# A change to a kernel

A Trainium2 kernel in Tile. Each change is traced through the code before it is run; then its result is given, and at the end why.

## The inputs

The reference program's inputs, by name, type and shape:

~~~text
x: float32 [16, 256, 320]
ctx_2048: float32 [16, 256, 512]
fside_S_0: float32 [256]
L0_xattn_Wq: float32 [320, 320]
L0_xattn_Wk: float32 [512, 320]
L0_xattn_Wv: float32 [512, 320]
L0_xattn_Wk_ip: float32 [512, 320]
L0_xattn_Wv_ip: float32 [512, 320]
L0_xattn_Wout: float32 [320, 320]
L0_xattn_bout: float32 [320]
L1_xattn_W_q: float32 [320, 320]
L1_xattn_W_k: float32 [512, 320]
L1_xattn_W_v: float32 [512, 320]
L1_xattn_W_k_ip: float32 [512, 320]
L1_xattn_W_v_ip: float32 [512, 320]
L1_xattn_W_out: float32 [320, 320]
L1_xattn_b_out: float32 [320]
~~~

## The kernel

This version passes the check below. Parts that the changes do not touch are left out, as marked.

~~~python
# ... lines 1 to 4 stand in the diff
from concourse import mybir
from concourse.masks import make_identity
# ... lines 7 to 13 stand in the diff
PSUM = bass.MemoryType.PSUM
DRAM = bass.MemoryType.DRAM
B = 16
S = 256
H = 20
HP = 24
D = 16
CP = 384
E = 512
T0 = 77
NIP = 4
BI = B * NIP
T1 = S - NIP
DUP = S // 2 - NIP
SCALE = 0.25
EPS2 = 1e-24
NG = H // 4
# ... lines 31 to 45 stand in the diff
    tc: tile.TileContext,
    xT_d: bass.AP,
    cT_d: bass.AP,
# ... lines 49 to 70 left out
):
    nc = tc.nc
    f = lambda ap: ap.bitcast(F32)
# ... lines 74 to 96 stand in the diff
    def buf(tag, shape, dtype=F32, bufs=1, name=None):
        if tag in ("wB", "wD", "vr"):
            return sb.tile(shape, dtype, tag=tag, name=name or tag, bufs=bufs)
        size = 1
        for d in shape[1:]:
            size *= d
        if tag not in slots:
            slots[tag] = [0, dtype] + [const_tile([128, max(size, words.get(tag, 0))], f"{tag}_{i}", dtype) for i in range(bufs)]
        n, kind, *ring = slots[tag]
        assert kind == dtype and len(ring) == bufs, tag
        slots[tag][0] += 1
        t = ring[n % bufs][: shape[0], :size]
        names = "abcd"[: len(shape) - 1]
        if len(names) > 1:
            t = t.rearrange(f"p ({' '.join(names)}) -> p {' '.join(names)}", **dict(zip(names, shape[1:])))
        return t
    def const_tile(shape, tag, dtype=F32):
        return const.tile(shape, dtype, tag=tag, name=tag)
    kd = [dram.tile([B // 2, 3, CP, 2, S], F32, name="kd0"), dram.tile([B, 3, CP, 1, S], F32, name="kd1")]
    vipd = dram.tile([BI, CP], F32, name="vipd")
    x1d = dram.tile([B, CP, S], F32, name="x1d")
# ... lines 118 to 121 left out
    tmask = const_tile([128, 7], "tmask")
# ... lines 123 to 126 left out
    def weights(w_d, tag, half=None):
        rows, n = w_d.shape
        kt = rows // 128
# ... lines 130 to 157 left out
    def prod(out, lhs, rhs, kt):
        terms = [(k, a, b) for k in range(kt) for a, b in ((0, 0), (0, 1), (1, 0))]
        first = last = None
        for i, (k, a, b) in enumerate(terms):
            last = mm(out, lhs(a, k), rhs(b, k), start=i == 0, stop=i == len(terms) - 1)
            first = first or last
        return first, last
    def context(b, n):
        tiles = []
        for k in range(0, 4, 3 - n):
            raw = buf("raw", [128, 512], bufs=SIZES["RAW"], name="craw")
            src = cT_d[:, b * S : (b + n) * S].rearrange("(k p) t -> p k t", p=128)
# ... lines 170 to 179 left out
    qs = [const_tile([128, 4, S], f"qs{i}", FR) for i in range(SIZES["NR"])]
    ks = [const_tile([128, 4, S], f"ks{i}", FR) for i in range(SIZES["NR"])]
# ... lines 182 to 189 left out
    V0W, V1W = 17, 21
    vr = [buf("vr", [128, 3, H * V0W + 16], bufs=2) for i in range(2)]
    vcols = lambda v, w: v[:, :, : H * w].rearrange("p t (h e) -> p t h e", e=w)
    for v in vr:
        nc.gpsimd.memset(v, 0.0)
        for t in range(2):
            nc.vector.tensor_scalar_add(
                vcols(v, V0W)[:, t, :, 16], vcols(v, V0W)[:, t, :, 16], tmask[:, t : t + 1]
            )
        nc.vector.memset(vcols(v, V0W)[:, 2, :, 16], 1.0)
    wq = [weights(wq0_d, "wE", tmask[:, 3:4])]
    wv0 = weights(wv0_d, "wC")
    wvi0 = weights_by_row(wvi0_d, 320)
    wo = [weights(wo0_d, "wF", tmask[:, 4:5])]
    mk = const_tile([128, 8], "mk")
    dma(mk, mk_d)
    bo = const_tile([128, 2, 3], "bo")
    dma(bo[:, 0, :], bo0_d)
# ... lines 208 to 214 stand in the diff
    rn = const_tile([128, BI], "rn")
    cipn = buf("raw", [128, 512], bufs=SIZES["RAW"], name="cipn")[:BI]
    dma(cipn, cip_d)
    sq = buf("raw", [128, 512], bufs=SIZES["RAW"], name="sq")[:BI]
    nc.vector.tensor_mul(sq, cipn, cipn)
    nrm = buf("mx", [128, 1], bufs=2, name="nrm")[:BI]
    nc.vector.tensor_reduce(nrm, sq, axis=AX.X, op=ALU.add)
    nc.scalar.activation(nrm, nrm, AF.Sqrt)
    nc.vector.tensor_scalar_max(nrm, nrm, 1e-12)
    nc.vector.reciprocal(nrm, nrm)
# ... lines 225 to 231 stand in the diff
    bmask = const_tile([128, CP], "bmask")
    dma(bmask, bmask_d)
    kmask = const_tile([128, 3, 32], "kmask")
    dma(kmask, kmask_d.rearrange("(m p) c -> p m c", p=128))
    def keys_out(d, m, kst):
        rows = slice(m * 128, (m + 1) * 128)
        for r, s in ((slice(0, 2), 0), (slice(2, 3), 1)):
            n = r.stop - r.start
            dma(
                d[r, rows].rearrange("r p b t -> p r (b t)"),
# ... lines 242 to 249 stand in the diff
        for m in range(3):
# ... lines 251 to 269 stand in the diff
            )
# ... lines 271 to 281 stand in the diff
        nc.scalar.activation(M[:, 0, T0:], src, AF.Copy, scale=0.5)
        nc.vector.scalar_tensor_tensor(M[:, 1, T0:], src, 0.5, f(M[:, 0, T0:]), op0=ALU.mult, op1=ALU.subtract)
        yield 1300
# ... lines 285 to 301 stand in the diff
        w1["k"] = weights(wk1_d, "wA")
        yield 100
        w1["v"] = weights(wv1_d, "wC")
        yield 100
        wvi1 = weights_by_column(wvi1_d)
# ... lines 307 to 313 stand in the diff
        ind1 = buf("ind", [2, 2, S], FR)
        nc.scalar.activation(ind1, ident[:2, :2].unsqueeze(2).to_broadcast([2, 2, S]), AF.Copy, scale=-1.0)
        w1["ind"] = ind1
        dma(vipd, vip)
        for i in range(2):
            v = buf("wD", [128, 2, 640], bufs=2, name="v1t")
            nc.gpsimd.memset(v, 0.0)
            nc.vector.memset(vcols(v, V1W)[:, 0, :, 16], 1.0)
            nc.vector.tensor_scalar_add(vcols(v, V1W)[:, 1, :, 16], vcols(v, V1W)[:, 1, :, 16], tmask[:, 2:3])
# ... lines 323 to 380 stand in the diff
                nc.vector.tensor_mul(vc[:, 0, :, 17:21], ip, rnb)
                nc.scalar.copy(G[:, 0, :], g[:, 0:128])
                nc.scalar.copy(G[:, 1, 4:], g[:, 128:T1])
                nc.vector.tensor_sub(G[:, 4, :], g[:, 0:128], f(G[:, 0, :]))
            else:
                tm = tmask[:, 2:3]
                nc.vector.scalar_tensor_tensor(vc[:, 1, :, 17:21], ip, tm, rnb, op0=ALU.mult, op1=ALU.mult)
                nc.scalar.activation(G[:, 2, :], g[:, 0:128], AF.Copy, scale=tm)
                nc.scalar.activation(G[:, 3, 4:], g[:, 128:T1], AF.Copy, scale=tm)
                nc.vector.scalar_tensor_tensor(
                    G[:, 5, :], g[:, 0:128], tm, f(G[:, 2, :]), op0=ALU.mult, op1=ALU.subtract
                )
                nc.vector.tensor_scalar_mul(G[:, 5, :], f(G[:, 5, :]), 2.0)
                nc.vector.scalar_tensor_tensor(
                    G[:, 6, 4:], g[:, 128:T1], tm, f(G[:, 3, 4:]), op0=ALU.mult, op1=ALU.subtract
                )
# ... lines 397 to 403 stand in the diff
                kb[:, s],
                f(kip[:, s, :, 4 * b : 4 * b + 4]).unsqueeze(2).to_broadcast([128, 3, 32, NIP]),
                kmask.unsqueeze(3).to_broadcast([128, 3, 32, NIP]),
            )
        return kb.rearrange("p s m c n -> p s m (c n)")
    def blocks1(b):
        vb = buf("vb", [128, CP])
# ... lines 411 to 418 stand in the diff
            hl[:, 2], f(hl[:, 2]), neg, src[:, 2], op0=ALU.mult, op1=ALU.add
        )
        return hl
# ... lines 422 to 428 stand in the diff
            yield 900
    def queries(l, a):
        qh = buf("q", [128, 2, 3, S], FR)
        def evac(m, pp):
            nc.scalar.copy(qh[:, 0, m], pp)
            nc.vector.tensor_sub(qh[:, 1, m], pp, f(qh[:, 0, m]))
        yield from project(l, wq[l], a, evac)
        qd = dram.tile([3, CP, S], F32, tag=f"qd{l}", name=f"qd{l}", bufs=2)
        for r, s in ((0, 0), (1, 1), (2, 0)):
            dma(qd[r].rearrange("(m p) t -> p m t", p=128), qh[:, s])
# ... lines 439 to 460 stand in the diff
                    both = kt[:, k].rearrange("p s n -> p (s n)")
                    mm(sf[:, : 2 * NT], qt(h), both, start=k + h == 0, stop=k + h == 3)
            sp = buf("sp", [128, T0], bufs=2)
            nc.scalar.copy(sp, sf[:, NT : NT + T0])
            nc.vector.tensor_add(sp, sp, sf[:, :T0])
            mx = buf("mx", [128, 1], bufs=2)
            nc.vector.tensor_reduce(mx, sp, axis=AX.X, op=ALU.max)
            nc.vector.tensor_scalar_mul(mx, mx, -SCALE)
            tp = buf("tp", [128, T0], bufs=2)
            zs = buf("zs", [128, 1], bufs=2)
            nc.scalar.activation(tp, sp, AF.Exp, bias=mx, scale=SCALE, accum_out=zs)
            nc.vector.reciprocal(zs, zs)
# ... lines 473 to 479 stand in the diff
        nc.scalar.copy(tph[:, 0], tpp[:T0, :S])
# ... lines 481 to 539 stand in the diff
        nc.scalar.copy(mt, mp[:8, :S])
# ... lines 541 to 600 stand in the diff
        nc.vector.reciprocal(rz, nt[:, :, :, 16])
        nc.vector.tensor_mul(rz[:, 1], rz[:, 1], mk)
        tmp = buf("tmp", [128, 2, 8, 16], bufs=2)
        nc.vector.tensor_mul(tmp, nt[:, :, :, 0:16], rz.unsqueeze(3).to_broadcast([128, 2, 8, 16]))
# ... lines 605 to 620 stand in the diff
                y[:, m], pp, bo[:, l, m : m + 1], resid[:, m], op0=ALU.add, op1=ALU.add
# ... lines 622 to 698 stand in the diff
        rz = buf("rz", [128, 2, 8], bufs=2)[:, 0]
        nc.vector.reciprocal(rz, na[:, :, 16])
        nc.vector.tensor_mul(
            hn[:, g // 2, :, g % 2], na[:, :, 0:16], rz.unsqueeze(2).to_broadcast([128, 8, 16])
# ... lines 703 to 831 stand in the diff
    "wq1", "wk1", "wki1", "wv1", "wvi1", "wo1", "bo1",
    "ind0", "tmask", "bmask", "kmask",
]
def _layout(np, inputs):
    a = {k: np.asarray(v) for k, v in inputs.items()}
    x, c = a["x"], a["ctx_2048"]
    def cols_dh(w):
        w = w.reshape(w.shape[0], H, D).transpose(0, 2, 1)
        return np.pad(w, ((0, 0), (0, 0), (0, HP - H))).reshape(w.shape[0], CP)
    def twice(w, axis):
        return np.concatenate([w, np.take(w, range(256, 320), axis)], axis)
# ... lines 843 to 850 left out
    o = {
# ... lines 852 to 855 left out
        "mk": np.tile(a["fside_S_0"].reshape(8, 32).T, (4, 1)),
# ... lines 857 to 879 left out
def kernel(**inputs):
# ... lines 881 to 885 left out
    for name, a in zip(_ORDER, _layout(_np, inputs)):
        arrays[f"in_{name}_dram"] = a
        args.append(nc.dram_tensor(f"in_{name}_dram", a.shape, F32, kind="ExternalInput").ap())
    args.append(nc.dram_tensor("out_0_dram", (B, CP, S), F32, kind="ExternalOutput").ap())
# ... lines 890 to 894 left out
~~~

## The check

Each version is built for the chip and then run in the instruction-level simulator with its race detector on. The run must end, and the outputs must be finite and agree with the reference within bounds. A version can fail by a data race, a semaphore race, a deadlock, NaN or inf, wrong values, a read of memory that it has not written, or a refusal by the build. The simulator fills memory that was never written with NaN and refuses most reads of bytes that still belong to an earlier tile. Tile gives a tile its slot at its first write; tiles of one tag take their slots in the order in which the code first writes them, while other ready work may be reordered; a deadlock over slots is found when the kernel is built. The race detector takes semaphore waits and drains, with what follows from them, as order. Queue order serves between TensorE's matmuls and transposes, except in the row-tile case below; on another engine it does not order a compute instruction's write after an earlier compute instruction's read, whatever the distance. It also counts as data races, when nothing orders them, two engines on one PSUM bank and 32-partition quadrant, reads included; two matmuls from different row tiles of one tiling mode into one bank and quadrant; and two Pool instructions in which different Q7 cores both read or both write the same 16 partitions, the cores being counted from each operand's start partition. A wait on an engine's compute instruction covers its earlier compute instructions. Most reads of SBUF or PSUM bytes last written under another tensor's name are refused, padding included.

## Change 1, to the kernel above

~~~diff
--- before.py
+++ after.py
@@ -1,4 +1,3 @@
-import heapq
 from contextlib import ExitStack
 import concourse.bass as bass
 import concourse.tile as tile
@@ -7,7 +6,6 @@
 from concourse._compat import with_exitstack
 F32 = mybir.dt.float32
 FR = mybir.dt.float32r
-I32 = mybir.dt.int32
 AF = mybir.ActivationFunctionType
 ALU = mybir.AluOpType
 AX = mybir.AxisListType
@@ -31,15 +29,11 @@
 KS0 = 127
 KS1 = 50
 XROW = 48
-SPANS = dict(
-    k0=(-1.591, -1.107), m0t=(-0.704, -0.489), v0=(-1.092, -0.493), o0=(-1.428, -0.546), m0=(-0.199, -0.009),
-    h0=(0, 1.06), c0=(0.191, 0.732), w1=(-1.253, -1.219), w2=(-0.65, -0.64), w3=(-0.127, 0.246),
-    w4=(1.408, 1.454), k1=(-1.027, -0.632), t1=(-0.428, -0.053), n1=(0.198, 0.787), o1=(-1.002, -0.387),
-    m1=(-0.456, -0.267), h1=(0.03, 1.195), c1=(0.223, 0.634),
-)
-SIZES = dict(RAW=3, KST=2, NP=4, VP=1, NR=3, LAG=0.498, GAP=1936, CTA=2, CTB=2, WB=4, HL=2, NP1=4, M=2)
-BANKS = {"Y": 1, "T": 2, "P": 1, "G": 1, "I": 1}
-TAGS = {"F": "Y", "Y": "Y", "H": "G", "G0": "G", "G1": "I", "M0": "I", "M1": "P"}
+SIZES = dict(RAW=3, KST=2, NP=4, NR=3, CTA=2, CTB=2, WB=4, M=2)
+NS = B * NG
+RATE = (3900, 3500)
+PINNED = {mybir.EngineType.PE}
+BANKS = {"T": 2, "P": 1, "X": 3}
 @with_exitstack
 def xattn2(
     ctx: ExitStack,
@@ -74,23 +68,12 @@
     mm = nc.tensor.matmul
     def dma(out, in_):
         nc.sync.dma_start(*(f(ap) if ap.dtype == FR else ap for ap in (out, in_)))
-    def after(late, early):
-        tc.add_manual_dep(
-            late.ins,
-            early.ins.name,
-            mybir.DependencyInfo(mybir.DependencyClass.NoSync, mybir.DependencyReason.DATA),
-            reason="order in a bank",
-        )
     const = ctx.enter_context(tc.tile_pool(name="const", bufs=1))
     dram = ctx.enter_context(tc.tile_pool(name="dram", bufs=1, space=DRAM))
     ps = ctx.enter_context(tc.tile_pool(name="ps", bufs=2, space=PSUM))
     sb = ctx.enter_context(tc.tile_pool(name="sb", bufs=2))
-    turn = {}
-    def bank(use):
-        tags = TAGS.get(use, use)
-        n = turn[use] = turn.get(use, -1) + 1
-        t = tags[n % len(tags)]
-        return ps.tile([128, 512], F32, tag=t, name=use, bufs=BANKS[t])
+    def bank(tag="X"):
+        return ps.tile([128, 512], F32, tag=tag, name=tag, bufs=BANKS[tag])
     def scores():
         return ps.tile([128, 1024], F32, tag="S", name="S", bufs=1).rearrange("p (h t) -> p h t", h=4)
     words, slots = {"ctb": 1024, "cta": 1024, "raw": 512, "kb": 768, "si": 256, "mt": S, "mx": 1}, {}
@@ -208,7 +191,9 @@
     dma(bo[:, 1, :], bo1_d)
     zone = const_tile([128, 32], "zone")
     nc.vector.memset(zone, 0.0)
-    nc.vector.memset(zone[:, 21:22], 4.0)
+    nc.vector.memset(zone[:, 21:22], 1.0)
+    mhalf = const_tile([128, NG * 8], "mhalf")
+    nc.vector.memset(mhalf, -0.5)
     pip = const_tile([128, 8, 32], "pip")
     nc.gpsimd.memset(pip, 0.0)
     hsn = const_tile([128, 3, 8, 2, 16], "hsn")
@@ -225,7 +210,7 @@
     dg = buf("raw", [128, 512], bufs=SIZES["RAW"], name="dg")[:BI]
     nc.vector.memset(dg[:, BI : BI + 128], 1.0)
     nc.vector.tensor_scalar_mul(dg[:, :BI], ident[:BI, :BI], nrm)
-    rp = bank("G1")
+    rp = bank()
     mm(rp[:, :BI], dg[:, BI : BI + 128], dg[:, :BI], start=True, stop=True)
     nc.vector.tensor_copy(rn, rp[:, :BI])
     kip = const_tile([128, 2, 3, BI], "kip", FR)
@@ -242,8 +227,6 @@
                 kst[:, s].rearrange("p b t -> p (b t)").unsqueeze(1).to_broadcast([128, n, kst.shape[2] * S]),
             )
     def keys0(c):
-        if c:
-            get("v0", 2 * c - 1), get("m0t", 2 * c - 1)
         if c not in ct0:
             ct0[c] = context(2 * c, 2)
         ct = ct0[c]
@@ -251,19 +234,16 @@
             ms = slice(m * 128, (m + 1) * 128)
             kst = buf("kst", [128, 2, 2, S], FR, bufs=SIZES["KST"])
             for w, lo, hi, a, z in ((wk0, 0, 96, 0, T0), (wki0, T0 - 1, S, T0, S)):
-                kp = bank("F")[:, : 2 * (hi - lo)].rearrange("p (b t) -> p b t", b=2)
+                kp = bank()[:, : 2 * (hi - lo)].rearrange("p (b t) -> p b t", b=2)
                 prod(kp, lambda s, k: w(s, k, ms), lambda s, k: ct(s, k)[:, :, lo:hi], 4)
                 halves(kst[:, 0, :, a:z], kst[:, 1, :, a:z], kp[:, :, a - lo : z - lo])
                 yield 2000
             keys_out(kd[0][c], m, kst)
     def values0_(b):
-        get("k0", b // 2)
-        if b >= 2:
-            get("h0", b - 2)
         ct, i = ct0[b // 2], b % 2
         V = vr[b % 2]
         for t, w, lo, sc in ((0, wv0, 0, tmask[:, 0:1]), (1, wvi0, 0, tmask[:, 1:2]), (2, wvi0, 128, 1.0)):
-            vp = bank("F")[:, :320]
+            vp = bank()[:, :320]
             prod(vp, lambda s, k: ct(s, k)[:, i, lo : lo + 128], lambda s, k: w(s, k), 4)
             nc.scalar.activation(
                 vcols(V, V0W)[:, t, :, 0:16], vp.rearrange("p (h d) -> p h d", d=D), AF.Copy, scale=sc
@@ -271,11 +251,10 @@
             yield 1600
         return V
     def tokens0(b):
-        get("k0", b // 2)
         ct, i = ct0[b // 2], b % 2
         M = buf("M", [T0, 2, S], FR, bufs=SIZES["M"])
         nc.gpsimd.memset(f(M[:, :, :T0]), 0.0)
-        gp = bank("F")
+        gp = bank()
         lo = 64
         prod(gp[:T0, : S - lo], lambda s, k: ct(s, k)[:, i, :T0], lambda s, k: ct(s, k)[:, i, lo:S], 4)
         src = gp[:T0, T0 - lo : S - lo]
@@ -285,17 +264,13 @@
         return M
     w1, v1t, gmt = {}, [], []
     def weights1():
-        for c in range(B // 2):
-            get("k0", c)
-        for b in range(B):
-            get("v0", b), get("m0t", b)
         cip = buf("ctb", [128, 2, 4, BI], FR, bufs=SIZES["CTB"], name="cip")
         raw = buf("raw", [128, 4, BI], bufs=SIZES["RAW"], name="cipT")
         dma(raw, cipT_d.rearrange("(k p) n -> p k n", p=128))
         halves(cip[:, 0], cip[:, 1], raw)
         wki1 = weights_by_column(wki1_d)
         for m in range(3):
-            kp = bank("F")[:, :BI]
+            kp = bank()[:, :BI]
             prod(kp, lambda s, k: wki1(s, k, slice(m * 128, m * 128 + 128)), lambda s, k: cip[:, s, k], 4)
             halves(kip[:, 0, m], kip[:, 1, m], kp)
             yield 2000
@@ -307,7 +282,7 @@
         vip = buf("raw", [128, 512], bufs=SIZES["RAW"], name="vip")[:BI, :CP]
         for m in range(3):
             ms = slice(m * 128, m * 128 + 128)
-            vp = bank("F")[:BI, :128]
+            vp = bank()[:BI, :128]
             prod(vp, lambda s, k: cip[:, s, k], lambda s, k: wvi1(s, k, ms), 4)
             nc.vector.tensor_copy(vip[:, ms], vp)
             yield 500
@@ -323,58 +298,45 @@
             v1t.append(v)
         yield 100
     def weights2():
-        for b in range(B):
-            get("o0", b)
         wq.append(weights(wq1_d, "wE", tmask[:, 3:4]))
         return
         yield
     def weights4():
-        for b in range(B):
-            get("c0", b)
         wo.append(weights(wo1_d, "wF", tmask[:, 4:5]))
         return
         yield
     def weights3():
-        for b in range(B):
-            get("h0", b)
-        for i in range(2):
-            gm = buf("vr", [128, 3 * (H * V0W + 16)], FR, bufs=2, name="gm")
-            gm = gm[:, : 7 * 128].rearrange("p (g n) -> p g n", n=128)
-            nc.gpsimd.memset(f(gm), 0.0)
-            gmt.append(gm)
+        gm = buf("vr", [128, 3 * (H * V0W + 16)], FR, bufs=2, name="gm")
+        gm = gm[:, : 7 * 128].rearrange("p (g n) -> p g n", n=128)
+        nc.gpsimd.memset(f(gm), 0.0)
+        gmt.append(gm)
         return
         yield
     ct1 = {}
     def keys1(b):
-        get("w1")
-        if b:
-            get("t1", b - 1)
         ct = ct1[b] = context(b, 1)
         for m in range(3):
             ms = slice(m * 128, (m + 1) * 128)
             kst = buf("kst", [128, 2, 2, S], FR, bufs=SIZES["KST"]).rearrange("p s b t -> p (s b t)")
             kst = kst[:, : 2 * S].rearrange("p (s b t) -> p s b t", s=2, b=1)
-            kp = bank("H")[:, :T1]
+            kp = bank()[:, :T1]
             prod(kp, lambda s, k: w1["k"](s, k, ms), lambda s, k: ct(s, k)[:, :T1], 4)
             halves(kst[:, 0, 0, :T1], kst[:, 1, 0, :T1], kp)
             nc.gpsimd.tensor_copy(kst[:, :, 0, T1:], f(kip[:, :, m, 4 * b : 4 * b + 4]))
             keys_out(kd[1][b], m, kst)
             yield 1700
     def tokens1(b):
-        get("k1", b), get("w3")
-        if b >= 2:
-            get("h1", b - 2)
         ct = ct1[b]
         V, G = v1t[b % 2], gmt[b % 2]
         vc = vcols(V, V1W)
         for t, lo, sc in ((0, 0, 1.0), (1, DUP, tmask[:, 2:3])):
-            vp = bank("H")[:, :320]
+            vp = bank()[:, :320]
             prod(vp, lambda s, k: ct(s, k)[:, lo : lo + 128], w1["v"], 4)
             nc.scalar.activation(vc[:, t, :, 0:16], vp.rearrange("p (h d) -> p h d", d=D), AF.Copy, scale=sc)
             yield 1600
         rnb = rn[:, 4 * b : 4 * b + 4].unsqueeze(1).to_broadcast([128, H, NIP])
         for t, lo in ((0, 0), (1, DUP)):
-            g = bank("H")[:, :S]
+            g = bank()[:, :S]
             prod(g, lambda s, k: ct(s, k)[:, lo : lo + 128], ct, 4)
             ip = g[:, T1:S].unsqueeze(1).to_broadcast([128, H, NIP])
             if t == 0:
@@ -397,7 +359,6 @@
             yield 1500
         return V, G
     def image1(b):
-        get("w1")
         kb = buf("kb", [128, 2, 3, 32, NIP], FR)
         for s in range(2):
             nc.vector.tensor_mul(
@@ -411,8 +372,8 @@
         dma(vb, vipd[NIP * b : NIP * (b + 1)].unsqueeze(0).to_broadcast([32, NIP, CP]))
         nc.vector.tensor_mul(vb, vb, bmask)
         return vb
-    def split(src, neg, eng):
-        hl = buf("hl", [128, 5, S], FR, bufs=SIZES["HL"])
+    def split(src, neg, eng, tag):
+        hl = buf(tag, [128, 5, S], FR)
         nc.scalar.copy(hl[:, 0:3], src)
         eng.tensor_sub(hl[:, 3:5], src[:, 0:2], f(hl[:, 0:2]))
         nc.vector.scalar_tensor_tensor(
@@ -422,7 +383,7 @@
     def project(l, w, a, evac):
         terms = [(s, k, t) for k in range(2) for s, t in ((0, k), (0, 3 + k), (1, k))] + [(0, 2, 2), (1, 2, 2)]
         for m in range(3):
-            pp = bank(f"G{l}")[:, :S]
+            pp = bank()[:, :S]
             for i, (s, k, t) in enumerate(terms):
                 mm(pp, w(s, k, slice(m * 128, (m + 1) * 128)), a[:, t], start=i == 0, stop=i == len(terms) - 1)
             evac(m, pp)
@@ -439,22 +400,24 @@
         return qh, qd
     def stack_rows(d):
         return d.rearrange("r (d h) t -> (r d) h t", h=HP)
-    def load_x(b):
-        x = buf("x", [128, 3, S], bufs=2)
-        dma(x, xT_d[b].rearrange("(k p) t -> p k t", p=128))
+    def load(src, tag):
+        x = buf(tag, [128, 3, S])
+        dma(x, src.rearrange("(k p) t -> p k t", p=128))
         return x
-    def before0(b, x):
-        xs = split(x, tmask[:, 5:6], nc.gpsimd)
-        qh, qd = yield from queries(0, xs)
+    def queries0(b):
+        x = load(xT_d[b], "xq")
+        xs = split(x, tmask[:, 5:6], nc.gpsimd, "hq")
+        return (yield from queries(0, xs))
+    def semantic0(b):
+        qh, qd = get("q0", b)
         NT = 96
-        get("k0", b // 2)
         kt = buf("kb", [128, 3, 2, NT], FR, name="kt")
         for s, r in ((0, 0), (1, 2)):
             dma(kt[:, :, s], kd[0][b // 2, r].rearrange("(m p) b t -> p m b t", p=128)[:, :, b % 2, :NT])
         mh = get("m0t", b)
         tps = []
         for t in range(2):
-            sf = bank("G0")
+            sf = bank()
             for k in range(3):
                 qt = lambda h: qh[:, h, k, t * 128 : (t + 1) * 128]
                 for h in range(2):
@@ -473,7 +436,7 @@
             nc.vector.tensor_scalar_mul(tp, tp, zs)
             tps.append(tp)
             yield 1000
-        tpp = bank("G0")
+        tpp = bank()
         for t in range(2):
             nc.tensor.transpose(tpp[:T0, t * 128 : (t + 1) * 128], tps[t], ident)
         tph = buf("tph", [T0, 2, S], FR, bufs=2)
@@ -481,59 +444,51 @@
         nc.vector.tensor_sub(tph[:, 1], tpp[:T0, :S], f(tph[:, 0]))
         yield 500
         rs = buf("rs", [128, 2, S], bufs=2)
-        rp = bank("G0").rearrange("p (t q) -> p t q", t=2)
-        prev = None
+        rp = bank().rearrange("p (t q) -> p t q", t=2)
         for t in range(2):
-            a = mm(rp[:, t], mh[:, 0, t * 128 : (t + 1) * 128], tph[:, 1], start=True, stop=False)
-            if prev is not None:
-                after(a, prev)
-            prev = mm(rp[:, t], mh[:, 1, t * 128 : (t + 1) * 128], tph[:, 0], start=False, stop=True)
+            mm(rp[:, t], mh[:, 0, t * 128 : (t + 1) * 128], tph[:, 1], start=True, stop=False)
+            mm(rp[:, t], mh[:, 1, t * 128 : (t + 1) * 128], tph[:, 0], start=False, stop=True)
         nc.scalar.activation(rs, rp, AF.Exp, scale=SCALE)
         yield 500
         return qd, tph, rs, mh
-    def stacks0(b, g, qd):
-        i = b * NG + g
-        if i >= SIZES["NR"]:
-            passed(0, *divmod(i - SIZES["NR"], NG))
-        get("k0", b // 2)
-        Q, K = qs[i % SIZES["NR"]], ks[i % SIZES["NR"]]
+    QK, P, W, R = {}, {}, {}, {}
+    def stacks0(k):
+        b, g = divmod(k, NG)
+        Q, K = QK[k] = qs[k % SIZES["NR"]], ks[k % SIZES["NR"]]
         hs = slice(4 * g, 4 * g + 4)
-        dma(Q[0:XROW], stack_rows(qd)[:, hs])
         dma(K[0:XROW], stack_rows(kd[0][b // 2][:, :, b % 2])[:, hs])
-        return Q, K
-    def stacks1(b, g, qd):
-        i, n = b * NG + g, 2 * SIZES["NR"]
-        if i >= n:
-            passed(1, *divmod(i - n, NG))
-        else:
-            passed(0, B - 1, NG - 1)
-        get("k1", b)
-        k = i % n
-        Q, K = (x[k // 2][:, 2 * (k % 2) : 2 * (k % 2) + 2] for x in (qs, ks))
+        dma(Q[0:XROW], stack_rows(get("q0", b)[1])[:, hs])
+        if g < SIZES["NR"]:
+            _, tph, _, mh = get("s0", b)
+            dma(Q[XROW : XROW + T0], tph[:, 0:1].to_broadcast([T0, 4, S]))
+            dma(K[XROW : XROW + T0, :, T0:], mh[:, 0:1, T0:].to_broadcast([T0, 4, S - T0]))
+    def stacks1(k):
+        b, g = divmod(k - NS, NG)
+        n = 2 * SIZES["NR"]
+        i = ((NS - SIZES["NR"]) % SIZES["NR"]) * 2 + (k - NS) % n
+        Q, K = QK[k] = [x[i // 2 % SIZES["NR"]][:, 2 * (i % 2) : 2 * (i % 2) + 2] for x in (qs, ks)]
+        qd = get("o1", b)[0]
         for u in range(2):
             rows = slice(64 * u, 64 * u + XROW)
             hs = slice(4 * g + u, 4 * g + u + 3, 2)
-            if i < n:
+            if k - NS < n:
                 dma(K[64 * u + XROW : 64 * u + KS1], w1["ind"])
+            dma(K[rows], stack_rows(kd[1][b][:, :, 0])[:, hs])
             dma(Q[rows], stack_rows(qd)[:, hs])
-            dma(K[rows], stack_rows(kd[1][b][:, :, 0])[:, hs])
-        return Q, K
-    def maxima0(b, g, qd, tph, _, mh):
-        Q, K = stacks0(b, g, qd)
-        if g < SIZES["NR"]:
-            dma(Q[XROW : XROW + T0], tph[:, 0:1].to_broadcast([T0, 4, S]))
-            dma(K[XROW : XROW + T0, :, T0:], mh[:, 0:1, T0:].to_broadcast([T0, 4, S - T0]))
-        mn = buf("mn", [128, 2, 2, 4], FR, bufs=2)
-        for t in range(2):
-            sp = scores()
-            for h in range(4):
-                mm(
-                    sp[:, h], Q[: XROW + T0, h, t * 128 : (t + 1) * 128], K[: XROW + T0, h], start=True, stop=True
-                )
-            nc.vector.tensor_reduce(mn[:, t, 0], sp[:, :, :T0], axis=AX.X, op=ALU.max)
-            nc.vector.tensor_reduce(mn[:, t, 1], sp[:, :, T0:], axis=AX.X, op=ALU.max)
-            yield 460
-        mp = bank("M0")
+    maxes = {}
+    def score0(k, t):
+        Q, K = QK[k]
+        if t == 0:
+            maxes[k] = buf("mn", [128, 2, 2, 4], FR, bufs=2)
+        mn = maxes[k]
+        sp = scores()
+        for h in range(4):
+            mm(sp[:, h], Q[: XROW + T0, h, t * 128 : (t + 1) * 128], K[: XROW + T0, h], start=True, stop=True)
+        nc.vector.tensor_reduce(mn[:, t, 0], sp[:, :, :T0], axis=AX.X, op=ALU.max)
+        nc.vector.tensor_reduce(mn[:, t, 1], sp[:, :, T0:], axis=AX.X, op=ALU.max)
+    def maxima0(k):
+        Q, mn = QK[k][0], maxes[k]
+        mp = bank()
         for t in range(2):
             mm(mp[:8, t * 128 : (t + 1) * 128], mn[:, t].rearrange("p a h -> p (a h)"), ident_r, start=True, stop=True)
         mt = buf("mt", [8, S], FR, bufs=2)
@@ -541,60 +496,52 @@
         mdr = dram.tile([2, 4, S], F32, tag="mdr", name="mdr", bufs=3)
         dma(mdr.rearrange("a h t -> (a h) t"), mt)
         dma(Q[XROW + T0 : KS0], mdr)
-        yield 200
-        return Q, K
-    def heads0(b):
-        rs = get("o0", b)[2]
-        if b:
-            get("h0", b - 1)
-        P = {}
-        for g in range(NG + 1):
-            if g < NG:
-                Q, K = get("m0", b, g)
-                for p in range(2):
-                    P[2 * g + p] = buf("P", [128, 2, 2, S], bufs=SIZES["NP"])
-            for t in range(2):
-                if g < NG:
-                    st = [bank("T").rearrange("p (h t) -> p h t", h=2) for p in range(2)]
-                    for p in range(2):
-                        for j in range(2):
-                            mm(st[p][:, j], K[:KS0, 2 * p + j, t * 128 : (t + 1) * 128], Q[:KS0, 2 * p + j], start=True, stop=True)
-                    for p in range(2):
-                        pt = P[2 * g + p][:, t]
-                        nc.scalar.activation(pt, st[p], AF.Exp, scale=SCALE)
-                        nc.gpsimd.tensor_mul(pt, pt, rs[:, t : t + 1].to_broadcast([128, 2, S]))
-                    yield 460
-                    if t == 1:
-                        results["scored", 0, b, g] = True
-                if t == 0 and g > 0:
-                    pv = bank("P")
-                    v = get("v0", b)
-                    first = values0(b, g - 1, pv, v, P, 0)
-                    second = values0(b, g - 1, pv, v, P, 1)
-                    for s in range(4):
-                        after(second[s], first[s])
-                    values0(b, g - 1, pv, v, P, 2)
-                    yield 1500
-                    settle0(b, g - 1, pv)
-    def values0(b, g, pv, v, P, vt):
+    def turned0(k, t):
+        rs = get("s0", k // NG)[2]
+        Q, K = QK[k]
+        for p in range(2):
+            if t == 0:
+                P[k, p] = buf("P", [128, 2, 2, S], bufs=SIZES["NP"])
+        st = [bank("T").rearrange("p (h t) -> p h t", h=2) for p in range(2)]
+        for p in range(2):
+            for j in range(2):
+                mm(st[p][:, j], K[:KS0, 2 * p + j, t * 128 : (t + 1) * 128], Q[:KS0, 2 * p + j], start=True, stop=True)
+        for p in range(2):
+            pt = P[k, p][:, t]
+            nc.scalar.activation(pt, st[p], AF.Exp, scale=SCALE)
+            nc.gpsimd.tensor_mul(pt, pt, rs[:, t : t + 1].to_broadcast([128, 2, S]))
+    def attend0(k):
+        b, g = divmod(k, NG)
+        v, pv = get("v0", b), bank("P")
+        for vt in range(3):
+            values0(k, pv, v, vt)
+        settle0(b, g, pv)
+    def slot0(k):
+        yield lambda: turned0(k, 0)
+        yield 0.25
+        yield lambda: ahead(k + 2, 0)
+        yield 0.5
+        yield lambda: turned0(k, 1)
+        yield lambda: stacks(k + 3)
+        yield 0.75
+        yield lambda: ahead(k + 2, 1)
+        if k > 0:
+            yield lambda: attend0(k - 1)
+        yield 1.0
+        yield lambda: maxima(k + 2)
+    def values0(k, pv, v, vt):
         t, o = ((0, 0), (0, S), (1, S))[vt]
-        return [
+        for s in range(4):
+            h = V0W * (4 * (k % NG) + s)
             mm(
                 pv[32 * s : 32 * s + 32, o : o + S],
-                v[:, vt, V0W * (4 * g + s) : V0W * (4 * g + s) + 32],
-                P[2 * g + s // 2][:, t, s % 2],
+                v[:, vt, h : h + 32],
+                P[k, s // 2][:, t, s % 2],
                 start=vt < 2,
                 stop=vt != 1,
             )
-            for s in range(4)
-        ]
-    def room(l, b):
-        n = l * B + b - 1
-        while n >= 0 and ("gathered", *divmod(n, B)) not in results:
-            step((f"c{n // B}", n % B))
-        return hsn
     def settle0(b, g, pv):
-        hn = room(0, b)
+        hn = hsn
         nt = buf("nt", [128, 2, 8, 32], bufs=2)
         nc.vector.transpose(nt.rearrange("p a f c -> p (a f c)"), pv)
         rz = buf("rz", [128, 2, 8], bufs=2)
@@ -605,16 +552,17 @@
         nc.gpsimd.tensor_add(hn[:, g // 2, :, g % 2], tmp[:, 0], tmp[:, 1])
         if g == NG - 1:
             nc.gpsimd.tensor_copy(hn[:, 2, :, 1], hn[:, 2, :, 0])
+            gather(0, b)
     def gather(l, b):
         hT = buf("hT", [128, 3, S])
         for p in range(3):
             nc.vector.transpose(hT[:, p], hsn[:, p].rearrange("p f r d -> p (f r d)"))
-        results["gathered", l, b] = True
+        results["gathered", l, b] = hT
         return hT
     def finish(l, hT, resid, extra=None):
         if extra is not None:
             yield from extra(hT)
-        hh = split(hT, tmask[:, 6:7], nc.vector)
+        hh = split(hT, tmask[:, 6:7], nc.vector, "ho")
         y = resid
         def evac(m, pp):
             nc.vector.scalar_tensor_tensor(
@@ -622,77 +570,95 @@
             )
         yield from project(l, wo[l], hh, evac)
         return y
-    def maxima1(b, g, qd):
-        Q, K = stacks1(b, g, qd)
-        mn = buf("mn", [128, 2, 2, 4], FR, bufs=2)[:, :, 0]
-        for t in range(2):
+    def both1(k, t):
+        a = k + 2 < 2 * NS and QK[k + 2]
+        c = NS <= k < 2 * NS and QK[k]
+        if a:
+            if t == 0:
+                maxes[k + 2] = buf("mn", [128, 2, 2, 4], FR, bufs=2)[:, :, 0]
             sp = scores()
+        if c:
+            st = [bank("T").rearrange("p (h t) -> p h t", h=2) for u in range(2)]
+            lo = (0, DUP)[t]
+            for j in range(2):
+                for u in range(2):
+                    rows = slice(64 * u, 64 * u + KS1)
+                    mm(st[u][:, j], c[1][rows, j, lo : lo + 128], c[0][rows, j], start=True, stop=True)
+        if a:
             for j in range(2):
                 for u in range(2):
                     rows = slice(64 * u, 64 * u + XROW)
-                    mm(sp[:, 2 * u + j], Q[rows, j, t * 128 : (t + 1) * 128], K[rows, j], start=True, stop=True)
-            nc.vector.tensor_reduce(mn[:, t], sp[:, :, :T1], axis=AX.X, op=ALU.max)
-            yield 460
-        mp = bank("M1")
+                    mm(sp[:, 2 * u + j], a[0][rows, j, t * 128 : (t + 1) * 128], a[1][rows, j], start=True, stop=True)
+            nc.vector.tensor_reduce(maxes[k + 2][:, t], sp[:, :, :T1], axis=AX.X, op=ALU.max)
+        if c:
+            for u in range(2):
+                if t == 0:
+                    P[k, u] = buf("P", [128, 2, 2, S], bufs=SIZES["NP"])
+                nc.scalar.activation(P[k, u][:, t], st[u], AF.Exp, scale=SCALE)
+    def maxima1(k):
+        Q, mn = QK[k][0], maxes[k]
+        mp = bank()
         for t in range(2):
             mm(mp[:4, t * 128 : (t + 1) * 128], mn[:, t], ident_r, start=True, stop=True)
         mt = buf("mt", [8, S], FR, bufs=2)[:4].unsqueeze(1)
         nc.scalar.copy(mt[:, 0], mp[:4, :S])
         for u in range(2):
             dma(Q[64 * u + XROW : 64 * u + KS1], mt[2 * u : 2 * u + 2].to_broadcast([2, 2, S]))
-        yield 200
-        return Q, K
-    def heads1(b):
-        (v, gm), nt = get("t1", b), get("n1", b)
-        get(*(("h1", b - 1) if b else ("h0", B - 1)))
-        P, W, R = {}, {}, {}
-        blocks = (((0, 0), (2, 1), (4, 0), (5, 1)), ((1, 0), (3, 1), (6, 1)))
-        for g in range(NG + 1):
-            if g < NG:
-                Q, K = get("m1", b, g)
-                for u in range(2):
-                    P[2 * g + u] = buf("P", [128, 2, 2, S], bufs=SIZES["NP"])
-            for t in range(2):
-                if g < NG:
-                    st = [bank("T").rearrange("p (h t) -> p h t", h=2) for u in range(2)]
-                    lo = (0, DUP)[t]
-                    for j in range(2):
-                        for u in range(2):
-                            rows = slice(64 * u, 64 * u + KS1)
-                            mm(st[u][:, j], K[rows, j, lo : lo + 128], Q[rows, j], start=True, stop=True)
-                    for u in range(2):
-                        nc.scalar.activation(P[2 * g + u][:, t], st[u], AF.Exp, scale=SCALE)
-                    yield 460
-                    if t == 1:
-                        results["scored", 1, b, g] = True
-                if g > 0:
-                    i = 2 * (g - 1) + t
-                    for n in range(2):
-                        yp = bank("Y").rearrange("p (h t) -> p h t", h=2)
-                        for k, (gb, kt) in enumerate(blocks[n]):
-                            mm(yp, gm[:, gb], R[i][:, kt], start=k == 0, stop=k == len(blocks[n]) - 1)
-                        nc.vector.tensor_mul(W[i][:, n], yp, W[i][:, n])
-                        yield 800
-                    nc.gpsimd.tensor_add(W[i][:, 0], W[i][:, 0], W[i][:, 1])
-            if g < NG:
-                for i in (2 * g, 2 * g + 1):
-                    R[i] = buf("ctb", [128, 2, 2, S], FR, bufs=SIZES["CTB"], name="ph")
-                    W[i] = buf("wB", [128, 2, 2, S], bufs=SIZES["WB"], name="wt")
-                    nc.scalar.activation(R[i], P[i], AF.Copy, scale=0.5)
-                    nc.gpsimd.tensor_sub(W[i], P[i], f(R[i]))
-            if g > 0:
-                pv = bank("P")
-                for n in range(2):
-                    for s in range(4):
-                        h = 4 * (g - 1) + s
-                        mm(pv[32 * s : 32 * s + 32, :S], v[:, n, V1W * h : V1W * h + 32], P[2 * (g - 1) + s % 2][:, n, s // 2], start=n == 0, stop=False)
-                yield 1000
-                settle1(b, g - 1, pv, W, nt)
-                yield 500
-    def settle1(b, g, pv, W, nt):
-        hn = room(1, b)
-        for s in range(4):
-            mm(pv[32 * s : 32 * s + 32, :S], zone, W[2 * g + s % 2][:, 0, s // 2], start=False, stop=True)
+    def rounded1(k, u):
+        R[k, u] = buf("ctb", [128, 2, 2, S], FR, bufs=SIZES["CTB"], name="ph")
+        W[k, u] = buf("wB", [128, 2, 2, S], bufs=SIZES["WB"], name="wt")
+        nc.scalar.activation(R[k, u], P[k, u], AF.Copy, scale=0.5)
+        nc.gpsimd.tensor_sub(W[k, u], P[k, u], f(R[k, u]))
+    blocks = (((0, 0), (2, 1), (4, 0), (5, 1)), ((1, 0), (3, 1), (6, 1)))
+    def norm1(k, u, n):
+        gm = get("t1", k // NG - B)[1]
+        yp = bank().rearrange("p (h t) -> p h t", h=2)
+        for i, (gb, kt) in enumerate(blocks[n]):
+            mm(yp, gm[:, gb], R[k, u][:, kt], start=i == 0, stop=i == len(blocks[n]) - 1)
+        nc.vector.tensor_mul(W[k, u][:, n], yp, W[k, u][:, n])
+    def attend1(k):
+        b, g = divmod(k - NS, NG)
+        v, pv = get("t1", b)[0], bank("P")
+        for n in range(2):
+            for s in range(4):
+                h = V1W * (4 * g + s)
+                mm(pv[32 * s : 32 * s + 32, :S], v[:, n, h : h + 32], P[k, s % 2][:, n, s // 2], start=n == 0, stop=False)
+        for n in range(2):
+            for s in range(4):
+                mm(pv[32 * s : 32 * s + 32, :S], zone, W[k, s % 2][:, n, s // 2], start=False, stop=n == 1)
+        settle1(b, g, pv)
+    def slot1(k):
+        last = k - 1 if k > NS else None
+        mine = k < 2 * NS
+        yield lambda: both1(k, 0)
+        if last:
+            yield lambda: norm1(last, 0, 0)
+        yield 0.33
+        if last:
+            yield lambda: norm1(last, 0, 1)
+        yield lambda: both1(k, 1)
+        if mine:
+            yield lambda: rounded1(k, 0)
+        yield lambda: stacks(k + 3)
+        if last:
+            yield lambda: norm1(last, 1, 0)
+        yield 0.67
+        if last:
+            yield lambda: norm1(last, 1, 1)
+        if mine:
+            yield lambda: rounded1(k, 1)
+        yield lambda: maxima(k + 2)
+        yield 1.0
+        if last:
+            yield lambda: attend1(last)
+        elif k == NS:
+            yield lambda: attend0(k - 1)
+    norms = {}
+    def settle1(b, g, pv):
+        hn = hsn
+        if g == 0:
+            norms[b] = buf("n1", [128, NG, 8, 6], bufs=2)
+        nt = norms[b]
         na = buf("nt", [128, 2, 8, 32], bufs=2, name="na")[:, 0]
         nc.vector.transpose(na.rearrange("p f c -> p (f c)"), pv[:, :S])
         nc.gpsimd.tensor_copy(nt[:, g], na[:, :, 16:22])
@@ -703,129 +669,136 @@
         )
         if g == NG - 1:
             nc.gpsimd.tensor_copy(hn[:, 2, :, 1], hn[:, 2, :, 0])
-    def close1(b, nt, si):
-        get("h1", b), get("w4")
+            gather(1, b)
+    def close1(b):
+        nt, si = norms[b], get("o1", b)[1]
+        hT, pool = results["gathered", 1, b], nc.gpsimd
         small = lambda n, t: buf(t, [128, NG, 8] + ([n] if n > 1 else []))
         u = small(1, "u")
-        nc.vector.tensor_mul(u, nt[:, :, :, 0], nt[:, :, :, 0])
-        nc.vector.scalar_tensor_tensor(u, u, EPS2, nt[:, :, :, 5], op0=ALU.mult, op1=ALU.max)
+        pool.tensor_mul(u, nt[:, :, :, 0], nt[:, :, :, 0])
+        nc.vector.scalar_tensor_tensor(u, u, EPS2 / 4, nt[:, :, :, 5], op0=ALU.mult, op1=ALU.max)
         r = small(1, "r")
-        nc.vector.tensor_single_scalar(r.bitcast(I32), u.bitcast(I32), 1, op=ALU.logical_shift_right)
-        nc.vector.tensor_scalar(
-            r.bitcast(I32), r.bitcast(I32), -1.0, float(0x5F3759DF), op0=ALU.mult, op1=ALU.add
-        )
-        w = small(1, "w")
-        for n in range(4):
-            nc.vector.tensor_mul(w, r, r)
-            nc.vector.scalar_tensor_tensor(w, w, -0.5, u, op0=ALU.mult, op1=ALU.mult)
-            nc.vector.scalar_tensor_tensor(r, w, 1.5, r, op0=ALU.add, op1=ALU.mult)
+        pool.tensor_tensor(r, u, mhalf.rearrange("p (f s) -> p f s", f=NG), op=ALU.pow)
         b4 = lambda t: t.unsqueeze(3).to_broadcast([128, NG, 8, NIP])
         a = small(NIP, "a")
-        nc.vector.tensor_mul(a, nt[:, :, :, 1:5], b4(r))
-        nc.vector.tensor_scalar_mul(a, a, 2.0)
+        pool.tensor_mul(a, nt[:, :, :, 1:5], b4(r))
         by_group = lambda t: t[:, :, : NG * NIP].rearrange("p f (g n) -> p g f n", n=NIP)
-        nc.vector.tensor_add(a, a, by_group(si))
+        pool.tensor_add(a, a, by_group(si))
         m4 = small(1, "m4")
         nc.vector.tensor_reduce(m4, a, axis=AX.X, op=ALU.max)
-        nc.vector.tensor_sub(a, a, b4(m4))
+        pool.tensor_sub(a, a, b4(m4))
         nc.scalar.activation(a, a, AF.Exp, scale=SCALE)
         z4 = small(1, "z4")
         nc.vector.tensor_reduce(z4, a, axis=AX.X, op=ALU.add)
         nc.vector.reciprocal(z4, z4)
-        nc.vector.tensor_mul(z4, z4, mk.unsqueeze(1).to_broadcast([128, NG, 8]))
+        pool.tensor_mul(z4, z4, mk.unsqueeze(1).to_broadcast([128, NG, 8]))
         pi = pip
-        nc.vector.tensor_mul(by_group(pi), a, b4(z4))
+        pool.tensor_mul(by_group(pi), a, b4(z4))
         pT = buf("pT", [128, S])
         nc.vector.transpose(pT, pi.rearrange("p f c -> p (f c)"))
         bd = blocks1(b)
-        hT = gather(1, b)
-        yield SIZES["GAP"]
+        yield 0
         def extra(hT):
             for p in range(3):
-                ip = bank("G1")[:, :S]
+                ip = bank()[:, :S]
                 mm(ip, bd[:, p * 128 : (p + 1) * 128], pT, start=True, stop=True)
                 nc.vector.tensor_add(hT[:, p], hT[:, p], ip)
                 yield 430
-        x = buf("x", [128, 3, S], bufs=2)
-        dma(x, x1d[b].rearrange("(k p) t -> p k t", p=128))
-        y = yield from finish(1, hT, x, extra)
+        y = yield from finish(1, hT, load(x1d[b], "xc"), extra)
         dma(out_d[b].rearrange("(k p) t -> p k t", p=128), y)
-    def open0(b):
-        return (yield from before0(b, load_x(b)))
     def close0(b):
-        get("h0", b)
-        x1 = yield from finish(0, gather(0, b), load_x(b))
+        x1 = yield from finish(0, results["gathered", 0, b], load(xT_d[b], "xc"))
         dma(x1d[b].rearrange("(k p) t -> p k t", p=128), x1)
     def open1(b):
-        get("w2"), get("c0", b)
-        x1 = buf("x", [128, 3, S], bufs=2)
-        dma(x1, x1d[b].rearrange("(k p) t -> p k t", p=128))
-        xs = split(x1, tmask[:, 5:6], nc.gpsimd)
+        xs = split(load(x1d[b], "xq"), tmask[:, 5:6], nc.gpsimd, "hq")
         qh, qd = yield from queries(1, xs)
         kb = image1(b)
-        sp = bank("G1")[:, :S]
+        sp = bank()[:, :S]
         prod(sp, lambda s, k: kb[:, s, k], lambda s, k: qh[:, s, k], 3)
         si = buf("si", [128, 8, 32], bufs=3)
         nc.vector.transpose(si.rearrange("p f c -> p (f c)"), sp)
         yield 1000
         return qd, si
-    def norms1(b):
-        return buf("n1", [128, NG, 8, 6], bufs=2)
-        yield
-    results, tasks, waiting = {}, {}, []
-    def task(key, start, end, cost, make):
-        tasks[key] = make
-        waiting.append((start, len(waiting), (end - start) / cost, key))
+    results, tasks = {}, {}
+    def task(key, due, make, *needs, at=-99.0):
+        tasks[key] = [due, make, needs, at]
+    def ready(key, now):
+        _, _, needs, at = tasks[key]
+        return at <= now and all(n in results for n in needs)
     def step(key):
-        make = tasks[key]
-        if callable(make):
-            tasks[key] = make = make()
+        t = tasks[key]
+        if callable(t[1]):
+            for n in t[2]:
+                get(*n)
+            t[1] = t[1]()
         try:
-            return next(make)
+            return next(t[1])
         except StopIteration as e:
             results[key] = e.value
-            return None
+            del tasks[key]
+            return 0
     def get(*key):
         while key not in results:
             step(key)
         return results[key]
-    def passed(l, b, g):
-        while ("scored", l, b, g) not in results:
-            step((f"h{l}", b))
-    def span(key, at, name, cost, make):
-        lo, hi = SPANS[name]
-        task(key, at + lo, at + hi, cost, make)
     for c in range(B // 2):
-        span(("k0", c), 2 * c, "k0", 12000, lambda c=c: keys0(c))
-    span(("w1",), B, "w1", 8000, weights1)
-    span(("w2",), B, "w2", 1, weights2)
-    span(("w3",), B, "w3", 1, weights3)
-    span(("w4",), B, "w4", 1, weights4)
+        task(("k0", c), 10 * c - 5, lambda c=c: keys0(c), *(((("v0", 2 * c - 1), ("m0t", 2 * c - 1))) if c else ()))
     for b in range(B):
-        span(("m0t", b), b, "m0t", 1300, lambda b=b: tokens0(b))
-        span(("v0", b), b, "v0", 4800, lambda b=b: values0_(b))
-        span(("o0", b), b, "o0", 6000, lambda b=b: open0(b))
-        span(("h0", b), b, "h0", 14300, lambda b=b: heads0(b))
-        span(("c0", b), b + 1, "c0", 2700, lambda b=b: close0(b))
-        t = B + SIZES["LAG"] + b
-        span(("k1", b), t, "k1", 5100, lambda b=b: keys1(b))
-        span(("t1", b), t, "t1", 6200, lambda b=b: tokens1(b))
-        span(("n1", b), t, "n1", 1, lambda b=b: norms1(b))
-        span(("o1", b), t, "o1", 3700, lambda b=b: open1(b))
-        span(("h1", b), t, "h1", 26000, lambda b=b: heads1(b))
-        span(("c1", b), t + 1, "c1", 5100 + SIZES["GAP"], lambda b=b: close1(b, get("n1", b), get("o1", b)[1]))
-        for g in range(NG):
-            u = 0.2 * g
-            span(("m0", b, g), b + u, "m0", 1150, lambda b=b, g=g: maxima0(b, g, *get("o0", b)))
-            span(("m1", b, g), t + u, "m1", 1150, lambda b=b, g=g: maxima1(b, g, get("o1", b)[0]))
-    heapq.heapify(waiting)
-    while waiting:
-        at, n, rate, key = heapq.heappop(waiting)
-        if key in results:
-            continue
-        cost = step(key)
-        if cost is not None:
-            heapq.heappush(waiting, (at + cost * rate, n, rate, key))
+        task(("m0t", b), 5 * b - 4, lambda b=b: tokens0(b), ("k0", b // 2))
+        task(("v0", b), 5 * b + 0.6, lambda b=b: values0_(b), ("k0", b // 2), at=5 * b - 4)
+        task(("q0", b), 5 * b - 5, lambda b=b: queries0(b), *([("s0", b - 1)] if b else []))
+        task(("s0", b), 5 * b - 3, lambda b=b: semantic0(b), ("q0", b), ("m0t", b))
+        task(("c0", b), 5 * b + 9, lambda b=b: close0(b), ("gathered", 0, b), at=5 * b + 6.2)
+        n = NS + 5 * b
+        before = [("k0", c) for c in range(B // 2)] + [(x, c) for c in range(B) for x in ("v0", "m0t")]
+        task(("k1", b), n - 3.5, lambda b=b: keys1(b), ("w1",), *([("t1", b - 1)] if b else []))
+        task(("t1", b), n + 0.6, lambda b=b: tokens1(b), ("k1", b), ("w3", b % 2), at=n - 4)
+        task(("o1", b), n - 3.5, lambda b=b: open1(b), ("w1",), ("w2",), ("c0", b), *([("o1", b - 1)] if b else []))
+        task(("c1", b), n + 9, lambda b=b: close1(b), ("gathered", 1, b), ("w4",), at=n + 5.9)
+    task(("w1",), NS - 5, weights1, *before)
+    task(("w2",), NS - 5, weights2, ("q0", B - 1))
+    for i in range(2):
+        task(("w3", i), NS + 0.5, weights3, at=NS - 4 + 5 * i)
+    task(("w4",), NS + 10, weights4, ("c0", B - 1))
+    spent = [0.0]
+    def fill(now, share):
+        spent[0] = max(spent[0] - share * RATE[now >= NS], -RATE[0])
+        while True:
+            left = [k for k in tasks if ready(k, now)]
+            if not left:
+                break
+            key = min(left, key=lambda k: tasks[k][0])
+            if spent[0] >= 0 and tasks[key][0] > now:
+                break
+            spent[0] += step(key)
+    def stacks(k):
+        if 0 <= k < 2 * NS:
+            (stacks0 if k < NS else stacks1)(k)
+    def ahead(k, t):
+        if k < NS:
+            score0(k, t)
+        else:
+            both1(k - 2, t)
+    def maxima(k):
+        if k < 2 * NS:
+            (maxima0 if k < NS else maxima1)(k)
+    with tc.manual_schedule(engines=PINNED):
+        for k in (0, 1, 2):
+            stacks(k)
+        for k in (0, 1):
+            for t in range(2):
+                score0(k, t)
+            maxima0(k)
+        for k in range(2 * NS + 1):
+            done = 0.0
+            for part in (slot0 if k < NS else slot1)(k):
+                if callable(part):
+                    part()
+                else:
+                    fill(k + part, part - done)
+                    done = part
+        for key in sorted(tasks, key=lambda k: tasks[k][0]):
+            get(*key)
 _ORDER = [
     "xT", "cT", "cip", "cipT", "mk",
     "wq0", "wk0", "wki0", "wv0", "wvi0", "wo0", "bo0",
~~~

### Trace

1. Hunks in order.
 - `heapq` and `I32` go. `SPANS`, `TAGS`, `after` and the round-robin `bank` go. `BANKS` becomes T 2, P 1, X 3.
 - `zone` column 21 goes from 4.0 to 1.0, and `mhalf` [128, 40] is new.
 - `bank()` now serves `rp`, `keys0`, `values0_`, `tokens0`, `weights1`, `keys1` and `tokens1`, and their inner `get` calls go. `weights3` makes one `gm` per call.
 - `split` takes a tag ("hq" or "ho"), and `load` takes "xq" or "xc". `before0` splits into `queries0` and `semantic0`.
 - `stacks0`/`stacks1` are indexed by k and fill `QK`; the order of their DMAs changes.
 - `score0`, `turned0`, `attend0`, `slot0`, `both1`, `norm1`, `attend1` and `slot1` replace the head generators.
 - `close1` uses Pool and `pow`. `gather` is called from the settle functions.
 - The task driver becomes `task/ready/step/get/fill` under `tc.manual_schedule(engines=PINNED)`.

2. PSUM space. S is [128, 1024] fp32, two banks, bufs 1. T takes 2, P 1, X 3. The total is 8 banks, which is what a partition has. It fits exactly.

3. Does the norm scale still agree? Before, column 21 carried 4s, so r was 1/(2·sqrt(s)), and `a` was multiplied by 2. Now `zone[:, 21:22]` is 1.0, u is max(Z²·`EPS2 / 4`, s), r = u^-0.5, and the factor 2 is gone. Both sides of the max were divided by 4, so the values match. The new `attend1` applies zone to n = 0 and n = 1 separately where the old code added the W halves first; the sum is the same. Whether Pool accepts `ALU.pow` in `tensor_tensor` is something the Trainium skill does not say.

4. Accumulation in `pv`. In `attend1`, n=0 has `start=True` for each s, each in its own quadrant 32s. The seven-column extras come with `start=False`. The PSUM page ties a clear to bank × quadrant, so the four strips do not disturb each other. In `values0`, vt=0 starts columns 0:S, vt=1 starts S:2S, and vt=2 adds to S:2S with `start=False`. The start at vt=1 clears bits of columns 0:S, but nothing accumulates there afterwards. PE is in `PINNED`, and code order puts vt=1 before vt=2. This holds without `after`.

5. Is the `vr` ring safe for `gm`? `("w3", 0)` has at = 76. `vr[0]` last serves b = 14, whose group k = 74 is attended in slot 75. `("w3", 1)` has at = 81; b = 15 ends with k = 79, attended in slot 80 by `elif k == NS`. No later reader of either `vr` tile follows its replacement.

6. Refill of `vr[b % 2]` by `values0_(b)`: at = 5b-4. The last reader of b-2 is k = 5b-6, attended in slot 5b-5. For b = 2: at 6, last read in slot 5. This is in order.

7. The removed `get("k0", b // 2)` in `stacks0` needs a substitute. Who writes `kd[0][c]` before its first read? The writer is `keys_out(kd[0][c], m, kst)` inside `keys0(c)`, which runs only when the task `("k0", c)` is stepped. Stepping happens in `fill` or in `get`.

8. First trip. Inside the `with`, the first statement is `for k in (0, 1, 2): stacks(k)`. No `fill` or `get` has been called; the loops above only register tasks. `stacks(0)` calls `stacks0(0)`: b = 0, g = 0, `Q, K = qs[0], ks[0]`, hs = 0:4. The next line is `dma(K[0:XROW], stack_rows(kd[0][b // 2][:, :, b % 2])[:, hs])`. It reads `kd[0][0]`, the DRAM tile "kd0" of [8, 3, 384, 2, 256], rows of index 0. `results` is empty and `keys0(0)` has not been entered.

9. Could an argument of that line force the task? It contains `kd`, `b` and `hs`, with no `get`. The next line evaluates `get("q0", b)`. `("q0", 0)` has no needs, and `queries0` works from xT, tmask, wq and qd and does not touch kd. Only then comes `get("s0", b)`, whose needs include `("m0t", 0)`, which needs `("k0", 0)`. So the three writes of `kd[0][0]` are traced after the read.

10. Could Tile reorder the DMA behind those writes? Its hook follows accesses in code order: the read comes first, so the later writes are write-after-read against it. That edge pins the read before the write. Could an omitted line have written the tile? Lines 118 to 121 and 182 to 189 are left out, but `keys_out` and `keys0` are defined after both, and the passing version got these bytes from the k0 task. Nothing printed writes kd before stack 0's key load.

11. Stacks 1 and 2 read heads 4:8 and 8:12 of the same block, but by then `get("s0", 0)` in stack 0 has run k0(0), so they are in order. Stack 0 alone reads early.

12. A middle boundary, b = 2, c = 1: `stacks(10)` comes in slot 7, after the fill at 7.5. `("k0", 1)` has due 5 and needs v0(1) (due 5.6) and m0t(1) (due 1), so overdue work completes it before that. Phase 1, `stacks1(80)` in slot 77 reads `kd[1][0]` with only `get("o1", 0)` before it. `("k1", 0)` is due 76.5 and needs w1, due 75, so the fill at 76.5 at the latest runs it first. These orders rest on due times and hold.

13. `both1(NS-2, t)` reached through `ahead(NS, t)`: c is False, and `QK[80]` was set in slot 77. In the last slot k = 160, a and c are both False. No index fails.

14. Weighing. The read in step 8 occurs on the very first stack, on every schedule, and precedes any output. Here the first access is a read of a tile with no write before it. It shows as a refused read of unwritten memory. NaN flowing from that DRAM block is the nearest alternative; Pool `pow` is a smaller risk. The forecast is failure by reading `kd[0][0]` before `keys0(0)` has written it.

Verdict before the run: it reads memory that it has not written, or goes out of bounds (chance of passing: 4 in 100).

### Result

The version produced NaN or inf.

~~~text
NonfiniteError: kd0_66 has 49152 nan elements, 100%
~~~

## Trying a fix

Steps 8 and 9 found this fault: `kd0_66` is the DRAM tile `kd[0]`, and 49152 is 48 rows × 4 heads × 256 columns, exactly the `K[0:XROW]` load. A repair must complete `("k0", b // 2)` before that read; `stacks1` likewise lacks `("k1", b)`.

~~~diff
--- before.py
+++ after.py
@@ -455,4 +455,5 @@
     def stacks0(k):
         b, g = divmod(k, NG)
+        get("k0", b // 2)
         Q, K = QK[k] = qs[k % SIZES["NR"]], ks[k % SIZES["NR"]]
         hs = slice(4 * g, 4 * g + 4)
@@ -468,4 +469,5 @@
         i = ((NS - SIZES["NR"]) % SIZES["NR"]) * 2 + (k - NS) % n
         Q, K = QK[k] = [x[i // 2 % SIZES["NR"]][:, 2 * (i % 2) : 2 * (i % 2) + 2] for x in (qs, ks)]
+        get("k1", b)
         qd = get("o1", b)[0]
         for u in range(2):
~~~

The first `get` traces all three writes of `kd[0][0]` before stack 0 reads it, and the key load still precedes the query load. By the due times both calls find finished tasks in later stacks, so the schedule there should stay as it was. PSUM use remains at eight banks. The remaining risk is a second fault hidden until now, such as Pool `pow` or a ring refilled too early by `fill`. Chance of passing: 77 in 100.

The patched version passed the check.

The run confirms that finishing `("k0", 0)` ahead of the key load cures the fault; the patched version was not run on a chip. No run tested `get("k1", b)` alone, and by step 12 it finds its task finished. The forecast's "all three writes" is wrong: three `keys_out` calls issue two DMAs each, so six. The new task driver stays, with two blocking `get` calls restored. The `pow` and ring risks raised no fault.

## Why change 1 failed

The rule comes from the check's text: memory that was never written holds NaN. That dependencies follow traced order, so that later writes cannot feed an earlier read, is not stated there; the result and the repair fit it.

Before the change, `get("k0", b // 2)` stood ahead of this read, and `get("o0", b)`, evaluated before `maxima0` was called, had already forced the same task.

A chip (not run) would load whatever HBM held there into the score keys of batch 0, heads 0 to 3, so it is harmed as well.

The trace in hindsight. Steps 8 to 10 decided the case. Step 14 ranked a refused read first and NaN only as "the nearest alternative"; the simulator delivered NaN.

Step 5 is false: "No later reader of either `vr` tile follows its replacement". In slot 80 `yield 1.0` runs `fill` at 81, where `("w3", 1)` (at 81, due 80.5) is stepped, before `attend0(79)` reads `vr[1]`. The patched version keeps this order and passed.

Step 4's "seven-column extras" is false: `zone` is 32 columns wide, with only column 21 nonzero.

Step 9's "three writes" is a miscount: six writes follow the read. The order it states is right.

The patched version shows no fault from Pool `pow`, the doubt of step 3; it settles nothing about the chip.

To carry over. When blocking `get` calls are replaced by task needs and due times, trace the prologue that runs before the first `fill`, and check that the producer of each tile read has been traced before that line, whether by an earlier `get` or by an earlier `fill`; a later `get` in the same function comes too late.
